# A change to a kernel

A Trainium2 kernel in raw Bass. Each change is traced through the code before it is run; then its result is given, and at the end why.

## The inputs

The reference program's inputs, by name, type and shape:

~~~text
x: float32 [3327, 256]
adj: float32 [3327, 3327]
L0_gnn_W: float32 [256, 256]
L0_gnn_a: float32 [512, 1]
L0_gnn_wtrans: float32 [512, 256]
L1_gnn_W: float32 [256, 256]
L1_gnn_b: float32 [256]
L2_gnn_weight: float32 [256, 256]
L3_gnn_t: float32 [1]
L3_gnn_weight: float32 [256, 256]
~~~

## The kernel

This version passes the check below. Parts that the changes do not touch are left out, as marked.

~~~python
from contextlib import ExitStack
import numpy as np
import concourse.bass as bass
from concourse import mybir
P = 128
F32 = mybir.dt.float32
F16 = mybir.dt.float16
F8 = mybir.dt.float8e4
U8 = mybir.dt.uint8
I32 = mybir.dt.int32
ALU = mybir.AluOpType
ACT = mybir.ActivationFunctionType
AX = mybir.AxisListType
N, F = 3327, 256
TILES = -(-N // P)
NP = TILES * P
PAIRS = TILES // 2
FB = F // P
# ... lines 19 to 25 left out
def general_program(nc, io, prefix="g_"):
    adj, adj_t, w_att_t, a_vec, wtrans, w1, b1, w2_t, t3, w3, out = (
        io[n] for n in ("adj", "adj_t", "w_att_t", "a_vec", "wtrans", "w1", "b1", "w2_t", "t3", "w3", "out"))
    with ExitStack() as ctx:
        def sb(name, shape, dt=F32):
            return ctx.enter_context(nc.sbuf_tensor(prefix + name, shape, dt))
        def ps(name):
            return ctx.enter_context(nc.psum_tensor(prefix + name, [P, 512], F32))
        def sem(name):
            return ctx.enter_context(nc.semaphore(prefix + name))
        xs = sb("xs", [P, TILES, F])
        h = sb("h", [P, TILES, F])
        ident = sb("ident", [P, P])
        ones = sb("ones", [P, P])
        w_att_sb = sb("w_att_sb", [P, FB, F])
        a_sb = sb("a_sb", [P, 2, FB])
# ... lines 42 to 46 left out
        wa = sb("wa", [P, 2, F])
        s_col = sb("s_col", [P, TILES])
        t_nodes = sb("t_nodes", [P, TILES])
# ... lines 50 to 55 left out
        rstd = sb("rstd", [P, TILES])
# ... lines 57 to 67 left out
        yt_sb = sb("yt_sb", [P, 2 * F])
# ... lines 69 to 72 left out
        ep = [ps(f"ep{i}") for i in range(2)]
# ... lines 74 to 76 left out
        wa_done = sem("wa_done")
# ... lines 78 to 133 left out
                    def step(inst, n):
                        inst.then_inc(lv, 1)
                        v.wait_ge(lv, n + 1)
                        return n + 1
# ... lines 138 to 216 left out
        elu = sem("elu")
        NG = len(GROUPS)
        VT = 17
        with nc.Block() as block:
# ... lines 221 to 236 left out
                        def step(inst, n):
                            inst.then_inc(vq, 1)
                            v.wait_ge(vq, base + n)
# ... lines 240 to 291 left out
            def _(pe):
                pe.nop().then_inc(tpd, 1)
                pe.nop().then_inc(ypd, 1)
                with pe.Fori(0, PAIRS) as k:
                    for p in range(2):
# ... lines 297 to 313 left out
                        for c in range(2 * FB):
                            tr = pe.transpose(ep[0][:, c * P:(c + 1) * P], y_sb[:, c * P:(c + 1) * P], ident[:])
                        tr.then_inc(epd, 1)
                        pe.wait_ge(epc, t + 1)
                        for c in range(2 * FB):
                            mm = pe.matmul(op[0][:, 0:F], yt_sb[:, c * P:(c + 1) * P], wtrans_sb[:, c, :],
                                           start=(c == 0), stop=(c == 2 * FB - 1))
                        mm.then_inc(opd, 1)
        def graph_layer(layer):
# ... lines 323 to 330 left out
            with nc.Block() as block:
# ... lines 332 to 339 left out
                def _(pe):
                    for p in range(2):
                        pe.nop().then_inc(y_done[p], 1)
                    with pe.Fori(0, PAIRS) as k:
                        for p in range(2):
# ... lines 345 to 347 left out
                            for j in range(TILES):
                                mm = pe.matmul(yp[p][:, 0:F], abuf[:, p, j * P:(j + 1) * P], h[:, j, :],
# ... lines 350 to 352 left out
                            for c in range(FB):
                                tr = pe.transpose(ep[p][:, c * P:(c + 1) * P], y_sb[:, p * F + c * P:p * F + (c + 1) * P], ident[:])
                            tr.then_inc(zt_done, 1)
                            pe.wait_ge(zt_here, t + 1)
                            for c in range(FB):
                                mm = pe.matmul(op[p][:, 0:F], yt_sb[:, p * F + c * P:p * F + (c + 1) * P], w_sb[layer][:, c, :],
# ... lines 359 to 401 left out
        with nc.Block() as block:
            @block.sync
            def _(sp):
                full = (TILES - 1) * P
                sp.dma_start(out[0:full, :].rearrange("(t p) f -> p t f", p=P), xs[:, 0:TILES - 1, :]).then_inc(stored, 16)
                sp.dma_start(out[full:N, :], xs[0:N - full, TILES - 1, :]).then_inc(stored, 16)
                sp.wait_ge(stored, 32)
def fast_program(nc, io, general, prefix="f_"):
    with ExitStack() as ctx:
        def sb(name, shape, dt=F32):
            return ctx.enter_context(nc.sbuf_tensor(prefix + name, shape, dt))
        def sem(name):
            return ctx.enter_context(nc.semaphore(prefix + name))
        HALF = TILES // 2
        HW = HALF * P
        UB = 4
        xs = sb("xs", [P, TILES, F])
        ident = sb("ident", [P, P])
        ones = sb("ones", [P, P])
        w_att_sb = sb("w_att_sb", [P, FB, F])
        a_sb = sb("a_sb", [P, 2, FB])
        wtrans_sb = sb("wtrans_sb", [P, 2 * FB, F])
        w_sb = {l: sb(f"w{l}_sb", [P, FB, F]) for l in (1, 2, 3)}
        b_row = sb("b_row", [P, F])
        t_col = sb("t_col", [P, 1])
# ... lines 427 to 440 stand in the diff
        t_nodes = sb("t_nodes", [P, TILES])
        s_rows = sb("s_rows", [TILES, P])
        ext = sb("ext", [P, 2])
# ... lines 444 to 450 left out
        neg_mean = sb("neg_mean", [P, TILES])
# ... lines 452 to 454 left out
        dinv, rstd = root[:, 0, :], root[:, 1, :]
# ... lines 456 to 458 left out
        bad = sb("bad", [P, 2 * TILES])
        flags = sb("flags", [P, 4])
        ubuf = sb("ubuf", [P, UB, F])
# ... lines 462 to 465 left out
        tb = sb("tb", [P, 2 * F])
        y_sb = sb("y_sb", [P, 2, 2 * F])
        quad = y_sb[:].rearrange("p r (b f) -> p (r b) f", b=2)
        yt_sb = sb("yt_sb", [P, 2 * F])
        ex = sb("ex", [P, F])
        w_res = sb("w_res", [P, F])
# ... lines 472 to 479 left out
        bank_a = [ps(f"bank_a{p}") for p in range(2)]
        bank_b = [ps(f"bank_b{p}") for p in range(2)]
        bank_c = [ps(f"bank_c{p}") for p in range(2)]
        ep, op = ps("ep"), ps("op")
# ... lines 484 to 489 left out
        w_here = sem("w_here")
# ... lines 491 to 494 left out
        wa_done = sem("wa_done")
        mean_done = sem("mean_done")
        cen = sem("cen")
# ... lines 498 to 503 stand in the diff
        s_stored = sem("s_stored")
        extd = sem("extd")
        expd = sem("expd")
        xlo = sem("xlo")
        xhi = sem("xhi")
        ud = sem("ud")
        adj_here = [sem(f"adj_here{i}") for i in range(2)]
        s_here = [sem(f"s_here{i}") for i in range(2)]
        cast_done = sem("cast_done")
        check_done = sem("check_done")
        a8_stored = [sem(f"a8_stored{i}") for i in range(2)]
        score_done = sem("score_done")
        masks_done = sem("masks_done")
        main_done = sem("main_done")
# ... lines 518 to 545 left out
        vp = sem("vp")
# ... lines 547 to 551 left out
        XCH = [(0, 6), (6, 14), (14, 20), (20, 26)]
        X1_RUNS = [(0, 10), (10, 14), (14, TILES - 2), (TILES - 2, TILES - 1), (TILES - 1, TILES)]
        LN0 = [(0, XCH[2][1]), (XCH[2][1], TILES)]
        LN1 = [(0, TILES - 2), (TILES - 2, TILES - 1), (TILES - 1, TILES)]
# ... lines 556 to 561 stand in the diff
                pair(k, False)
        with nc.Block() as block:
            @block.sync
            def _(sp):
                def wait(signal, value):
                    sp.wait_ge(signal, value)
                    if not isinstance(value, int):
                        sp.sem_inc(waited, 1)
                for c, (j0, j1) in enumerate(XCH):
                    sp.dma_start(xs[:, j0:j1, :], io["x"][:, j0:j1, :]).then_inc(x_here[c], 16)
                def load_half(t, hf):
                    sp.dma_start(adj32[:, hf, :], adj_t[bass.ds(t * P, P), hf * HW:(hf + 1) * HW])\
                      .then_inc(adj_here[hf], 16)
                def load_s(t, p):
                    sp.dma_start(s_tile[:, p, :], s_dram[bass.ds(t, 1), :].broadcast_to([P, P])).then_inc(s_here[p], 16)
                def pair(k, first):
                    for p in range(2):
                        t = 2 * k + p
                        for hf in range(2):
                            if not (first and p == 0):
                                wait(cast_done, 2 * t + hf - 1)
                                wait(check_done, 2 * t + hf - 1)
                            load_half(t, hf)
                        if first and p == 0:
                            wait(st_done, 2)
                            sp.dma_start(s_dram, s_rows[:]).then_inc(s_stored, 16)
                            wait(s_stored, 16)
                        if not first:
                            wait(score_done, 2 * t - 2)
                        load_s(t, p)
                        if not (first and p == 0):
                            wait(cast_done, 2 * t)
                            sp.dma_start(a8_dram[bass.ds(t - 1, 1), :, :].rearrange("a p c -> p (a c)"),
                                         a8[:, 1 - p, :].bitcast(U8)).then_inc(a8_stored[1 - p], 16)
                in_pairs(sp, pair)
                wait(cast_done, 2 * TILES)
                sp.dma_start(a8_dram[TILES - 1], a8[:, 1, :].bitcast(U8)).then_inc(a8_stored[1], 16)
# ... lines 599 to 631 left out
                for p in range(2):
                    wait(stored[p], 16 * PAIRS)
            @block.gpsimd
            def _(g):
                g.memset(minus_half[:], -0.5).then_inc(always, 1)
                g.wait_ge(always, 1)
                def inverse_root(lo, hi, which, turn):
                    g.wait_ge(ln, turn)
                    g.tensor_tensor(root[:, which, lo:hi], base[:, which, lo:hi], minus_half[:, which, lo:hi], ALU.pow)\
# ... lines 641 to 646 stand in the diff
                    for side in range(2):
                        g.tensor_tensor(xh[1, 0][:, bass.ds(j, 1), side * F:(side + 1) * F], ubuf[:, p:p + 1, :],
                                        colx[:, 1, side:side + 1, bass.ds(j, 1)].broadcast_to([P, 1, F]), ALU.mult)\
                         .then_inc(xhp, 1)
                with g.Fori(0, UB_ROUNDS) as k:
# ... lines 652 to 670 left out
            def _(a):
                def settle():
                    a.sem_inc(waited, 1)
                a.dma_start(w_att_sb[:], io["w_att_t"].rearrange("(c p) f -> p c f", p=P)).then_inc(w_here, 16)
                a.dma_start(a_sb[:], io["a_vec"].rearrange("p (s c) -> p s c", s=2)).then_inc(w_here, 16)
                a.dma_start(ident[:], io["ident"]).then_inc(w_here, 16)
                a.dma_start(wtrans_sb[:], io["wtrans"].rearrange("(c p) f -> p c f", p=P)).then_inc(late_here, 16)
                for layer, w in ((1, "w1"), (2, "w2_t"), (3, "w3")):
# ... lines 679 to 705 stand in the diff
                        a.activation(xh[0, 0][:, bass.ds(j, 1), s * F:(s + 1) * F], ubuf[:, p:p + 1, :], ACT.Copy,
                                     scale=colx[:, 0, s, bass.ds(j, 1)]).then_inc(xhi, 1)
                a.wait_ge(expd, 2)
# ... lines 709 to 712 left out
                def x0_step(j, p):
                    a.wait_ge(xlo, 4 * (j - UB) + 4)
# ... lines 715 to 722 left out
                x0_high(TILES - 1, (TILES - 1) % UB)
                a.wait_ge(extd, 3)
                a.activation(fac[:].rearrange("p t g -> p g t"), farg[:], ACT.Exp).then_inc(expd, 1)
# ... lines 726 to 734 stand in the diff
                    a.wait_ge(small, A_STEPS * t + A_STEPS)
# ... lines 736 to 754 stand in the diff
                        a.wait_ge(scale_done, 1 + max(0, run - 2))
                    for j in range(lo, hi + 1):
                        if j < hi:
# ... lines 758 to 762 left out
                        if j > lo:
                            b = j - 1
                            a.wait_ge(ud, TILES + b + 1)
                            a.wait_ge(freed, b + 1)
# ... lines 767 to 778 left out
                for layer in L:
                    def product(t, p):
                        a.wait_ge(mm_done[layer], t + 1)
                        if layer == 2:
                            a.activation(y_sb[:, p, 0:F], bank_a[p][:, 0:F], ACT.Copy).then_inc(z_done[2], 1)
# ... lines 784 to 787 left out
                    def turned(t):
                        a.wait_ge(zt_psum[layer], t + 1)
                        a.activation(yt_sb[:, 0:F], ep[:, 0:F], ACT.Copy).then_inc(zt_done[layer], 1)
                    def pair(k, first):
                        for p in range(2):
                            t = 2 * k + p
                            if not (first and p == 0):
                                turned(t - 1)
                            product(t, p)
# ... lines 797 to 799 left out
            def _(pe):
                def settle():
                    pe.sem_inc(waited, 1)
                pe.wait_ge(vp, 1)
                with pe.Fori(0, 12):
                    for _ in range(2):
                        pe.matmul(bank_b[0][:, 0:P], ones[:], ones[:], start=True, stop=True)
                pe.wait_ge(w_here, 48)
                for f in range(FB):
                    for c in range(FB):
# ... lines 810 to 835 stand in the diff
                pe.matmul(op[:, 0:2 * P], ones[:], y_sb[:, 0, 0:2 * P], start=True, stop=True).then_inc(extd, 1)
                def turn(t, p, done, ready, blocks, per=1):
                    pe.wait_ge(ready, per * t + per)
                    for c in range(blocks):
                        tr = pe.transpose(ep[:, c * P:(c + 1) * P], y_sb[:, p, c * P:(c + 1) * P], ident[:])
                    tr.then_inc(done, 1)
                def project(t, w, blocks, turned, done):
                    pe.wait_ge(turned, t + 1)
                    for c in range(blocks):
                        mm = pe.matmul(op[:, 0:F], yt_sb[:, c * P:(c + 1) * P], w[:, c, :],
                                       start=(c == 0), stop=(c == blocks - 1))
                    mm.then_inc(done, 1)
                def attention_epilogue(t, p, part, first=False):
                    if part == 0:
                        turn(t, p, yt_psum, y_done, 2 * FB, 2)
                    else:
                        if first:
                            pe.wait_ge(late_here, 16 * 6)
                        else:
# ... lines 855 to 887 stand in the diff
                    if part == 0:
                        turn(t, p, zt_psum[layer], z_done[layer], FB)
                    else:
                        if first and layer == 1:
                            pe.wait_ge(x_done, TILES)
                        elif first:
# ... lines 894 to 897 left out
                for layer in L:
# ... lines 899 to 903 left out
                    def tile(q, p, r, n):
# ... lines 905 to 909 left out
                        for j in range(TILES):
                            if j in (10, 20):
                                layer_epilogue(layer, t - 1, 1 - p, (10, 20).index(j))
                            mm = block(j, p, r)
                        mm.then_inc(mm_done[layer], 1)
                    at = {(0, 18): 0, (1, 4): 1} if layer < 3 else {(0, 12): 0, (0, 22): 1}
# ... lines 916 to 937 left out
                    if layer == 1:
                        pe.wait_ge(flagd, 1)
                        pe.matmul(bank_c[0][:, 0:1], ones[:], flags[:, 3:4], start=True, stop=True).then_inc(flagd, 1)
# ... lines 941 to 945 left out
            def _(v):
                def settle():
                    v.sem_inc(waited, 1)
                v.memset(ones[:], 1.0).then_inc(vp, 1)
                v.memset(dcol[:], 1.0).then_inc(vp, 1)
                def chain(sem, n):
                    count = [n]
                    def step(inst):
                        inst.then_inc(sem, 1)
                        count[0] += 1
                        v.wait_ge(sem, count[0])
                    return step
                def means(step, lo, hi):
                    step(v.tensor_tensor(mean[:, lo:hi], stats[:, lo:hi, 1], stats[:, lo:hi, 4], ALU.add))
                    step(v.tensor_scalar(neg_mean[:, lo:hi], mean[:, lo:hi], -0.5, None, ALU.mult))
                def variances(step, lo, hi):
                    far, var = apart[:, lo:hi], base[:, 1, lo:hi]
                    step(v.tensor_tensor(far, stats[:, lo:hi, 1], stats[:, lo:hi, 4], ALU.subtract))
                    step(v.scalar_tensor_tensor(far, far, 0.25, far, ALU.mult, ALU.mult))
# ... lines 965 to 975 stand in the diff
                    for j in range(j0, j1):
                        v.bn_stats(stats[:, j, :], xs[:, j, :]).then_inc(vst, 1)
                    v.wait_ge(vst, j1)
# ... lines 979 to 1000 stand in the diff
                step(v.tensor_scalar(y_sb[:, 0, P:2 * P], ident[:], ext[:, 1:2], None, ALU.mult))
                v.wait_ge(extd, 1)
                step(v.tensor_reduce(ext[:, 0:1], op[:, 0:P], AX.X, ALU.max))
                step(v.tensor_reduce(ext[:, 1:2], op[:, P:2 * P], AX.X, ALU.min))
                for g, rate in enumerate((1.0, ALPHA)):
                    step(v.tensor_scalar(colx[:, g, 0, :], t_nodes[:], ext[:, 0:1], rate, ALU.subtract, ALU.mult))
                    last = v.tensor_scalar(colx[:, g, 1, :], t_nodes[:], ext[:, 1:2], -rate, ALU.subtract, ALU.mult)
                    if g == 0:
                        step(last)
                last.then_inc(extd, 1)
# ... lines 1011 to 1013 left out
                v.wait_ge(vp, WA_COPIED)
                step(v.tensor_copy(dcol[:, :, :, 0:2], cview))
                step(v.tensor_tensor(dcol[:, :, :, 2:4], cview, dcol[:, :, :, 0:2], ALU.subtract))
# ... lines 1017 to 1049 stand in the diff
                            v.wait_ge((xhi, xhp)[g], 2 * j + side + 1)
                            cols = slice(side * F, (side + 1) * F)
                            v.scalar_tensor_tensor(xh[g, 1][:, bass.ds(j, 1), cols], ubuf[:, p:p + 1, :],
                                                   colx[:, g, side, bass.ds(j, 1)], xh[g, 0][:, bass.ds(j, 1), cols],
                                                   ALU.mult, ALU.subtract).then_inc(xlo, 1)
                with v.Fori(0, UB_ROUNDS) as k:
# ... lines 1056 to 1066 left out
                v.tensor_scalar(farg[:, 3, :], farg[:, 3, :], SPREAD - 1.0, None, ALU.min).then_inc(extd, 1)
                v.wait_ge(late_here, 96)
                v.wait_ge(xlo, 4 * TILES)
# ... lines 1070 to 1077 left out
                def combine(t, p):
                    n = A_STEPS * t
                    v.wait_ge(main_done, t + 1)
                    cs = csb[:]
                    v.tensor_copy(cs, bank_c[p][:, 0:10].rearrange("p (g c) -> p g c", g=2)).then_inc(small, 1)
                    v.wait_ge(small, n + 1)
                    v.tensor_tensor(dsum[:].rearrange("p (g s) -> p g s", g=2), csb[:, :, 0:2], csb[:, :, 2:4], ALU.add).then_inc(small, 1)
                    v.tensor_tensor(rowsum[:, bass.ds(t, 1)], csb[:, 0, 4:5], csb[:, 1, 4:5], ALU.add).then_inc(small, 1)
                    v.wait_ge(small, n + 2)
                    f = fac[:, bass.ds(t, 1), :].rearrange("p a g -> p (a g)")
                    v.tensor_tensor(dsum[:], dsum[:], f, ALU.mult).then_inc(small, 1)
                    v.wait_ge(small, n + 4)
                    v.scalar_tensor_tensor(den[:], dsum[:, 0:2], TINY, dsum[:, 2:4], ALU.max, ALU.add).then_inc(small, 1)
                    v.wait_ge(small, n + 5)
                    v.reciprocal(den[:], den[:]).then_inc(small, 1)
                    v.wait_ge(small, n + 6)
                    v.tensor_tensor(rfac[:, p, :].rearrange("p (g s) -> p g s", g=2), f.rearrange("p (g s) -> p g s", g=2),
                                    den[:].rearrange("p (a s) -> p a s", a=1).broadcast_to([P, 2, 2]), ALU.mult).then_inc(small, 1)
                    v.wait_ge(small, n + 7)
                    for s in range(2):
                        v.wait_ge(tb_done, 2 * t + s + 1)
                        cols = slice(s * F, (s + 1) * F)
                        v.scalar_tensor_tensor(y_sb[:, p, cols], bank_a[p][:, cols], rfac[:, p, s:s + 1], tb[:, cols],
                                               ALU.mult, ALU.add).then_inc(y_done, 1)
                def elu(t):
                    xt = xs[:, bass.ds(t, 1), :].rearrange("p a f -> p (a f)")
                    v.wait_ge(ex_done, t + 1)
                    v.scalar_tensor_tensor(w_res[:], op[:, 0:F], 0.0, xt, ALU.max, ALU.add).then_inc(xc, 1)
                    v.tensor_scalar(ex[:], ex[:], 1.0, -1.0, ALU.min, ALU.add).then_inc(xc, 1)
                    v.wait_ge(xc, 3 * t + 2)
                    v.tensor_tensor(xt, ex[:], w_res[:], ALU.add).then_inc(x_done, 1)
# ... lines 1109 to 1123 stand in the diff
                    means(ln_step, lo, hi)
                    ln_step(v.tensor_scalar(base[:, 0, lo:hi], rowsum[:, lo:hi], 1.0, None, ALU.max))
                    ln_step(v.tensor_scalar(has_one[:, lo:hi], rowsum[:, lo:hi], 0.0, 1.0 / SCALE, ALU.is_gt, ALU.mult))
                    variances(ln_step, lo, hi)
                def row_scales(run):
                    lo, hi = LN1[run]
# ... lines 1130 to 1134 left out
                def low1(lo, hi):
                    for j in range(lo, hi):
                        v.wait_ge(xhi, 2 * TILES + j + 1)
                        v.scalar_tensor_tensor(x_layer[1][:, j:j + 1, F:2 * F], ubuf[:, j % UB:j % UB + 1, :],
# ... lines 1139 to 1151 stand in the diff
                combine(TILES - 2, 0)
                row_scales(0)
                low1(0, X1_RUNS[1][1])
                elu(TILES - 2)
# ... lines 1156 to 1166 left out
                v.tensor_reduce(flags[:, 0:1], bad[:], AX.X, ALU.add).then_inc(flc, 1)
                v.tensor_scalar(farg[:, 0, :], rowsum[:], 0.0, None, ALU.is_le).then_inc(flc, 1)
                v.tensor_scalar(flags[:, 2:3], ext[:, 0:1], ext[:, 1:2], SPREAD - 2.0, ALU.subtract, ALU.is_gt).then_inc(flc, 1)
# ... lines 1170 to 1173 left out
                v.nop().then_inc(flagd, 1)
                for layer in L:
                    def product(t, p):
# ... lines 1177 to 1182 left out
                        else:
                            hi = x_layer[3][:, bass.ds(t, 1), 0:F].rearrange("p a f -> p (a f)")
                            lo = x_layer[3][:, bass.ds(t, 1), F:2 * F].rearrange("p a f -> p (a f)")
                            v.scalar_tensor_tensor(z, y, t_scaled[:], tl, ALU.mult, ALU.add).then_inc(zc[3], 1)
                            v.wait_ge(zc[3], 2 * t + 1)
                            v.scalar_tensor_tensor(z, hi, omt_scaled[:], z, ALU.mult, ALU.add).then_inc(zc[3], 1)
# ... lines 1189 to 1231 left out
                    def pair(k, first):
                        for p in range(2):
                            t = 2 * k + p
                            if layer != 2:
                                product(t, p)
                            if not (first and p == 0):
                                update(t - 1, 1 - p, k if p else k - 1, first)
                            if layer == 2 and not first:
                                norm(t - 2, p)
# ... lines 1241 to 1282 left out
~~~

## The check

Each version is built for the chip and then run in the instruction-level simulator with its race detector on. The run must end, and the outputs must be finite and agree with the reference within bounds. A version can fail by a data race, a semaphore race, a deadlock, NaN or inf, wrong values, a read of memory that it has not written, or a refusal by the build. The simulator fills memory that was never written with NaN and refuses most reads of bytes that still belong to an earlier tile.

## Change 1, to the kernel above

~~~diff
--- before.py
+++ after.py
@@ -427,14 +427,17 @@
         t_scaled = sb("t_scaled", [P, 1])
         omt_scaled = sb("omt_scaled", [P, 1])
         wa = sb("wa", [P, FB, 2])
+        dots = sb("dots", [P, TILES, 2])
         xh = {(g, part): sb(f"x{g}_{part}", [P, TILES, 2 * F], F16) for g in range(2) for part in range(2)}
         x_layer = {1: xh[0, 0], 2: xh[0, 1], 3: xh[1, 0]}
+        first_scores = xh[1, 1][:].rearrange("p j c -> p (j c)").bitcast(F32).rearrange("p (q c) -> p q c", q=4)
         dcol = sb("dcol", [P, TILES, 2, 5], F16)
         adj32 = sb("adj32", [P, 2, HW])
         a8 = sb("a8", [P, 2, NP], F8)
         a8_pair = adj32[:].rearrange("p r c -> p (r c)").bitcast(F8).rearrange("p (r w c) -> p r w c", r=2, w=2)
         above = sb("above", [P, 2, NP], F8)
         below = sb("below", [P, 2, NP], F8)
+        wa_rows = above[:].rearrange("p r c -> p (r c)").bitcast(F32)[:, 0:2 * F].rearrange("p (s f) -> p s f", s=2)
         score = sb("score", [P, HW])
         s_tile = sb("s_tile", [P, 2, P])
         s_col = sb("s_col", [P, TILES])
@@ -498,6 +501,10 @@
         turned_x = sem("turned_x")
         copied_x = sem("copied_x")
         dot = sem("dot")
+        dve_dot = sem("dve_dot")
+        rep_done = sem("rep_done")
+        half_main = sem("half_main")
+        pool_score = sem("pool_score")
         freed = sem("freed")
         dotd = sem("dotd")
         st_done = sem("st_done")
@@ -556,6 +563,15 @@
         A_STEPS = 7
         UB_ROUNDS = TILES // UB
         WA_COPIED = 3
+        PE_PAIRS = [0, 1, 3, 4, 7, 8, 10]
+        DVE_PAIRS = [m for m in range(PAIRS) if m not in PE_PAIRS]
+        def pair_slots(m):
+            buffer, n = (quad, PE_PAIRS.index(m)) if m in PE_PAIRS else (ubuf[:], DVE_PAIRS.index(m))
+            return buffer[:, 2 * (n % 2):2 * (n % 2) + 2, :]
+        def add_scores(eng, o, p, hf):
+            tj = t_nodes[:, hf * HALF:(hf + 1) * HALF].rearrange("p (j a) -> p j a", a=1).broadcast_to([P, HALF, P])
+            si = s_tile[:, p:p + 1, :].broadcast_to([P, HALF, P])
+            return eng.tensor_tensor(o.rearrange("p (j i) -> p j i", j=HALF), tj, si, ALU.add)
         def in_pairs(eng, pair):
             pair(0, True)
             with eng.Fori(1, PAIRS) as k:
@@ -641,6 +657,11 @@
                      .then_inc(powd, 1)
                 for n, (lo, hi) in enumerate(LN0):
                     inverse_root(lo, hi, slice(1, 2), n + 1)
+                g.wait_ge(extd, 2)
+                for t in range(2):
+                    g.wait_ge(s_here[t], 16)
+                    for hf in range(2):
+                        add_scores(g, first_scores[:, 2 * t + hf, :], t, hf).then_inc(pool_score, 1)
                 def x0_block(j, p):
                     g.wait_ge(ud, j + 1)
                     g.sem_inc(waited, 1)
@@ -679,27 +700,48 @@
                     a.dma_start(w_sb[layer][:], io[w].rearrange("(c p) f -> p c f", p=P)).then_inc(late_here, 16)
                 a.dma_start(b_row[:], io["b1"].rearrange("(a f) -> a f", a=1).broadcast_to([P, F])).then_inc(late_here, 16)
                 a.dma_start(t_col[:], io["t3"].rearrange("(a f) -> a f", a=1).broadcast_to([P, 1])).then_inc(late_here, 16)
-                def cast(t, p, pair_k, first):
-                    for hf in range(2):
-                        a.wait_ge(adj_here[hf], 16 * t + 16)
-                        if hf == 0 and not first:
-                            a.wait_ge(a8_stored[p], 16 * pair_k)
-                            a.wait_ge(masks_done, 4 * t - 4)
-                        settle()
-                        a.activation(a8[:, p, hf * HW:(hf + 1) * HW], adj32[:, hf, :], ACT.Copy, saturate=False).then_inc(cast_done, 1)
+                def cast(t, p, k, hf):
+                    a.wait_ge(adj_here[hf], 16 * t + 16)
+                    if hf == 0 and k is not None:
+                        a.wait_ge(a8_stored[p], 16 * k)
+                        a.wait_ge(masks_done, 4 * t - 4)
+                    settle()
+                    a.activation(a8[:, p, hf * HW:(hf + 1) * HW], adj32[:, hf, :], ACT.Copy, saturate=False)\
+                     .then_inc(cast_done, 1)
                 def centre(block, p, done):
                     a.activation(ubuf[:, p:p + 1, :], xs[:, block, :], ACT.Relu, bias=neg_mean[:, block]).then_inc(done, 1)
+                def copy_turned(m):
+                    if m in PE_PAIRS:
+                        n = PE_PAIRS.index(m)
+                        a.wait_ge(turned_x, n + 1)
+                        if n >= 2:
+                            a.wait_ge(dot, n - 1)
+                        a.activation((tb, yt_sb)[n % 2][:], (ep, bank_a[0])[n % 2][:], ACT.Copy).then_inc(copied_x, 1)
                 for c, (j0, j1) in enumerate(XCH):
                     a.wait_ge(mean_done, c + 1)
-                    for j in range(j0, j1):
-                        if j >= 4 and j % 2 == 0:
-                            a.wait_ge(turned_x, j // 2 - 1)
-                        a.activation(quad[:, j % 4, :], xs[:, j, :], ACT.Relu, bias=neg_mean[:, j:j + 1]).then_inc(cen, 1)
+                    for m in range(j0 // 2, j1 // 2):
+                        if m in PE_PAIRS[2:]:
+                            a.wait_ge(turned_x, PE_PAIRS.index(m) - 1)
+                        if m in DVE_PAIRS[2:]:
+                            a.wait_ge(dve_dot, 4 * DVE_PAIRS.index(m) - 4)
+                        for b in range(2):
+                            j = 2 * m + b
+                            a.activation(pair_slots(m)[:, b, :], xs[:, j, :], ACT.Relu, bias=neg_mean[:, j:j + 1])\
+                             .then_inc(cen, 1)
+                        if m > j0 // 2:
+                            copy_turned(m - 1)
+                    copy_turned(j1 // 2 - 1)
+                    if c == 0:
+                        a.wait_ge(wa_done, 2)
+                        a.activation(wa_rows.rearrange("p s f -> p (s f)"), bank_b[0][:], ACT.Copy).then_inc(wa_done, 1)
                 a.wait_ge(st_done, 1)
                 a.activation(s_rows[:], ep[0:TILES, 0:P], ACT.Copy).then_inc(st_done, 1)
-                cast(0, 0, 0, True)
+                cast(0, 0, None, 0)
+                cast(0, 0, None, 1)
                 a.wait_ge(extd, 2)
                 a.activation(colf[:], colx[:], ACT.Exp).then_inc(expd, 1)
+                cast(1, 1, None, 0)
+                cast(1, 1, None, 1)
                 def x0_high(j, p):
                     a.wait_ge(ud, j + 1)
                     for s in range(2):
@@ -726,9 +768,9 @@
                 def turn_copy(t):
                     a.wait_ge(yt_psum, t + 1)
                     a.activation(yt_sb[:], ep[:], ACT.Copy).then_inc(yt_done, 1)
-                def elu_exp(t, first=False):
+                def elu_exp(t):
                     a.wait_ge(o_done, t + 1)
-                    if not first:
+                    if not isinstance(t, int) or t > 0:
                         a.wait_ge(x_done, t)
                     a.activation(ex[:], op[:, 0:F], ACT.Exp).then_inc(ex_done, 1)
                 def below_part(t, p):
@@ -736,19 +778,20 @@
                     for s in range(2):
                         a.activation(tb[:, s * F:(s + 1) * F], bank_b[p][:, s * F:(s + 1) * F], ACT.Copy,
                                      scale=rfac[:, p, 2 + s:3 + s]).then_inc(tb_done, 1)
-                def pair(k, first):
-                    for p in range(2):
-                        t = 2 * k + p
-                        if not (first and p == 0):
-                            cast(t, p, k, first)
-                        if not first:
-                            turn_copy(t - 2)
-                            elu_exp(t - 2, False)
-                        if not (first and p == 0):
-                            below_part(t - 1, 1 - p)
-                pair(0, True)
-                with a.Fori(1, PAIRS) as k:
-                    pair(k, False)
+                def steady(t, p, k, last=False):
+                    cast(t, p, k, 1)
+                    turn_copy(t - 2)
+                    elu_exp(t - 2)
+                    below_part(t - 1, 1 - p)
+                    if not last:
+                        cast(t + 1, 1 - p, k if p == 0 else k + 1, 0)
+                cast(2, 0, 1, 0)
+                below_part(0, 0)
+                with a.Fori(1, PAIRS - 1) as k:
+                    for p in range(2):
+                        steady(2 * k + p, p, k)
+                for p in range(2):
+                    steady(TILES - 2 + p, p, PAIRS - 1, p == 1)
                 def x1_run(run):
                     lo, hi = X1_RUNS[run]
                     if run in (0, 3, 4):
@@ -810,26 +853,38 @@
                         mm = pe.matmul(bank_c[0][:, 2 * f:2 * f + 2], w_att_sb[:, c, f * P:(f + 1) * P], a_sb[:, :, c],
                                        start=(c == 0), stop=(c == FB - 1))
                 mm.then_inc(wa_done, 1)
-                for m in range(PAIRS + 1):
-                    if m < PAIRS:
-                        pe.wait_ge(cen, 2 * m + 2)
-                        if m >= 2:
-                            pe.wait_ge(copied_x, m - 1)
-                        for c in range(2 * FB):
-                            tr = pe.transpose((ep, bank_a[0])[m % 2][:, c * P:(c + 1) * P],
-                                              quad[:, (2 * m + c // FB) % 4, c % FB * P:(c % FB + 1) * P], ident[:])
-                        tr.then_inc(turned_x, 1)
-                    if m == 0:
-                        pe.wait_ge(vp, WA_COPIED)
-                    else:
-                        pe.wait_ge(copied_x, m)
-                        for b in range(2):
-                            for c in range(FB):
-                                n = b * FB + c
-                                mm = pe.matmul(op[:, 4 * m - 4 + 2 * b:4 * m - 2 + 2 * b],
-                                               (tb, yt_sb)[(m - 1) % 2][:, n * P:(n + 1) * P], wa[:, c, :],
-                                               start=(c == 0), stop=(c == FB - 1))
-                        mm.then_inc(dot, 1)
+                def turn_pair(n):
+                    m = PE_PAIRS[n]
+                    pe.wait_ge(cen, 2 * m + 2)
+                    if n >= 2:
+                        pe.wait_ge(copied_x, n - 1)
+                    for c in range(2 * FB):
+                        tr = pe.transpose((ep, bank_a[0])[n % 2][:, c * P:(c + 1) * P],
+                                          pair_slots(m)[:, c // FB, c % FB * P:(c % FB + 1) * P], ident[:])
+                    tr.then_inc(turned_x, 1)
+                def multiply_pair(n):
+                    m = PE_PAIRS[n]
+                    pe.wait_ge(copied_x, n + 1)
+                    for b in range(2):
+                        j = 2 * m + b
+                        for c in range(FB):
+                            at = (b * FB + c) * P
+                            mm = pe.matmul(op[:, 2 * j:2 * j + 2], (tb, yt_sb)[n % 2][:, at:at + P], wa[:, c, :],
+                                           start=(c == 0), stop=(c == FB - 1))
+                    mm.then_inc(dot, 1)
+                turn_pair(0)
+                pe.wait_ge(rep_done, 4)
+                rep = score[:, 0:2 * FB * P].rearrange("p (s c m) -> p s c m", s=2, c=FB)
+                for s in range(2):
+                    for c in range(FB):
+                        mm = pe.matmul(bank_b[0][:, s * F:(s + 1) * F], rep[:, s, c, :], w_att_sb[:, c, :],
+                                       start=(c == 0), stop=(c == FB - 1))
+                mm.then_inc(wa_done, 1)
+                pe.wait_ge(vp, WA_COPIED)
+                for n in range(1, len(PE_PAIRS)):
+                    turn_pair(n)
+                    multiply_pair(n - 1)
+                multiply_pair(len(PE_PAIRS) - 1)
                 pe.wait_ge(dotd, 1)
                 pe.transpose(ep[0:TILES, 0:P], s_col[:], ident[:]).then_inc(st_done, 1)
                 pe.wait_ge(dotd, 6)
@@ -855,33 +910,45 @@
                             pe.wait_ge(xc, 3 * t - 1)
                             pe.wait_ge(ex_done, t)
                         project(t, wtrans_sb, 2 * FB, yt_done, o_done)
-                def main(t, p, k, first, last=False):
+                def main_block(p, j, last=False):
+                    lo, hi = j * P, (j + 1) * P
+                    for g, (mask, bank) in enumerate(((above, bank_a[p]), (below, bank_b[p]))):
+                        mm = pe.matmul(bank[:], mask[:, p, lo:hi], xh[g, 0][:, j, :], start=(j == 0), stop=False)
+                        if last and g == 0:
+                            mm.then_inc(freed, 1)
+                        pe.matmul(bank[:], mask[:, p, lo:hi], xh[g, 1][:, j, :], start=False, stop=(j == TILES - 1))
+                        mm = pe.matmul(bank_c[p][:, 5 * g:5 * g + 5], mask[:, p, lo:hi], dcol[:, j, g, :],
+                                       start=(j == 0 and g == 0), stop=(j == TILES - 1), skip_group_check=True)
+                    return mm
+                def main(t, p, epilogues, last=False):
                     for j in range(TILES):
                         if j % HALF == 0:
                             pe.wait_ge(masks_done, 4 * t + 2 * (j // HALF) + 2)
-                            if j == 0 and not first:
+                            if j == 0:
                                 pe.wait_ge(y_done, 2 * t - 2)
                             settle()
-                        if first and p == 0:
-                            pe.wait_ge(xlo, 4 * j + 4)
-                        if not (first and p == 0) and j in (8, 14):
-                            attention_epilogue(t - 1, 1 - p, (8, 14).index(j), first and p == 1)
-                        lo, hi = j * P, (j + 1) * P
-                        for g, (mask, bank) in enumerate(((above, bank_a[p]), (below, bank_b[p]))):
-                            mm = pe.matmul(bank[:], mask[:, p, lo:hi], xh[g, 0][:, j, :], start=(j == 0), stop=False)
-                            if last and g == 0:
-                                mm.then_inc(freed, 1)
-                            pe.matmul(bank[:], mask[:, p, lo:hi], xh[g, 1][:, j, :], start=False, stop=(j == TILES - 1))
-                            mm = pe.matmul(bank_c[p][:, 5 * g:5 * g + 5], mask[:, p, lo:hi], dcol[:, j, g, :],
-                                           start=(j == 0 and g == 0), stop=(j == TILES - 1), skip_group_check=True)
+                        if j in epilogues:
+                            back, part, first = epilogues[j]
+                            attention_epilogue(t - back, p if back == 2 else 1 - p, part, first)
+                        mm = main_block(p, j, last)
                     mm.then_inc(main_done, 1)
+                pe.wait_ge(masks_done, 8)
+                for j in range(TILES):
+                    pe.wait_ge(xlo, 4 * j + 4)
+                    for p in range(2):
+                        mm = main_block(p, j)
+                        if j == TILES - 1:
+                            mm.then_inc(main_done, 1)
+                        elif j == HALF - 1 and p == 0:
+                            mm.then_inc(half_main, 1)
+                main(2, 0, {4: (2, 0, False), 9: (2, 1, True), 16: (1, 0, False), 21: (1, 1, False)})
+                steady = {8: (1, 0, False), 14: (1, 1, False)}
+                main(3, 1, steady)
+                with pe.Fori(2, PAIRS - 1) as k:
+                    for p in range(2):
+                        main(2 * k + p, p, steady)
                 for p in range(2):
-                    main(p, p, 0, True)
-                with pe.Fori(1, PAIRS - 1) as k:
-                    for p in range(2):
-                        main(2 * k + p, p, k, False)
-                for p in range(2):
-                    main(TILES - 2 + p, p, PAIRS - 1, False, p == 1)
+                    main(TILES - 2 + p, p, steady, p == 1)
                 def last_epilogue(part):
                     attention_epilogue(TILES - 1, 1, part)
                 def layer_epilogue(layer, t, p, part, first=False):
@@ -965,11 +1032,16 @@
                     step(v.tensor_tensor(var, stats[:, lo:hi, 2], stats[:, lo:hi, 5], ALU.add))
                     step(v.scalar_tensor_tensor(var, var, 1.0 / F, far, ALU.mult, ALU.add))
                     v.tensor_scalar(var, var, EPS, None, ALU.add).then_inc(ln, 1)
-                def copy_turned(m):
-                    v.wait_ge(turned_x, m + 1)
-                    if m >= 2:
-                        v.wait_ge(dot, m - 1)
-                    v.tensor_copy((tb, yt_sb)[m % 2][:], (ep, bank_a[0])[m % 2][:]).then_inc(copied_x, 1)
+                def dot_products(m):
+                    for b in range(2):
+                        v.wait_ge(cen, 2 * m + b + 1)
+                        for s in range(2):
+                            n = 4 * DVE_PAIRS.index(m) + 2 * b + s
+                            if n >= 2:
+                                v.wait_ge(dve_dot, n - 1)
+                            v.scalar_tensor_tensor((ex, w_res)[s][:], pair_slots(m)[:, b, :], 1.0, wa_rows[:, s, :],
+                                                   ALU.mult, ALU.mult, accum_out=dots[:, 2 * m + b, s:s + 1])\
+                             .then_inc(dve_dot, 1)
                 stat_step = chain(vs, 0)
                 for c, (j0, j1) in enumerate(XCH):
                     v.wait_ge(x_here[c], 16)
@@ -979,22 +1051,34 @@
                     means(stat_step, j0, j1)
                     v.nop().then_inc(mean_done, 1)
                     if c == 0:
+                        v.wait_ge(w_here, 48)
+                        v.wait_ge(vp, 1)
+                        rep = score[:, 0:2 * FB * P].rearrange("p (s c m) -> p s c m", s=2, c=FB)
+                        for s in range(2):
+                            for f in range(FB):
+                                v.tensor_scalar(rep[:, s, f, :], ones[:], a_sb[:, s, f:f + 1], None, ALU.mult)\
+                                 .then_inc(rep_done, 1)
                         v.wait_ge(wa_done, 1)
                         v.tensor_copy(wa[:], bank_c[0][:, 0:2 * FB].rearrange("p (c s) -> p c s", s=2)).then_inc(vp, 1)
-                    else:
-                        p0, p1 = XCH[c - 1]
-                        for m in range(p0 // 2, p1 // 2):
-                            copy_turned(m)
+                    if c == 1:
+                        v.wait_ge(wa_done, 3)
                     if c >= 2:
                         variances(stat_step, *LN0[c - 2])
-                for m in range(XCH[-1][0] // 2, PAIRS):
-                    copy_turned(m)
-                v.wait_ge(dot, PAIRS)
+                    for m in DVE_PAIRS:
+                        if c > 0 and XCH[c - 1][0] <= 2 * m < XCH[c - 1][1]:
+                            dot_products(m)
+                for m in DVE_PAIRS:
+                    if 2 * m >= XCH[-1][0]:
+                        dot_products(m)
+                v.wait_ge(dot, len(PE_PAIRS))
+                for m in PE_PAIRS:
+                    v.tensor_copy(dots[:, 2 * m:2 * m + 2, :], op[:, 4 * m:4 * m + 4].rearrange("p (j s) -> p j s", s=2))\
+                     .then_inc(dve_dot, 1)
+                v.wait_ge(dve_dot, 4 * len(DVE_PAIRS) + len(PE_PAIRS))
                 v.wait_ge(powd, 2)
-                dots = op[:, 0:2 * TILES].rearrange("p (j s) -> p s j", s=2)
-                v.tensor_tensor(s_col[:], dots[:, 0, :], rstd, ALU.mult).then_inc(dotd, 1)
+                v.tensor_tensor(s_col[:], dots[:, :, 0], rstd, ALU.mult).then_inc(dotd, 1)
                 step = chain(dotd, 1)
-                step(v.tensor_tensor(t_nodes[:], dots[:, 1, :], rstd, ALU.mult))
+                step(v.tensor_tensor(t_nodes[:], dots[:, :, 1], rstd, ALU.mult))
                 step(v.tensor_reduce(ext[:, 0:1], t_nodes[:], AX.X, ALU.max))
                 step(v.tensor_reduce(ext[:, 1:2], t_nodes[:], AX.X, ALU.min))
                 step(v.tensor_scalar(y_sb[:, 0, 0:P], ident[:], ext[:, 0:1], None, ALU.mult))
@@ -1017,33 +1101,45 @@
                 step(v.tensor_tensor(colx[:].rearrange("p g s t -> p (g s) t"), colx[:].rearrange("p g s t -> p (g s) t"),
                                      rstd.rearrange("p (a t) -> p a t", a=1).broadcast_to([P, 4, TILES]), ALU.mult))
                 v.nop().then_inc(expd, 1)
-                def prepare(t, p, k, first):
+                def split_adj(t, p, hf, scores):
+                    part = slice(hf * HW, (hf + 1) * HW)
+                    v.scalar_tensor_tensor(above[:, p, part], scores, 0.0, a8[:, p, part], ALU.is_gt, ALU.mult,
+                                           saturate=False).then_inc(masks_done, 1)
+                    v.scalar_tensor_tensor(below[:, p, part], scores, 0.0, a8[:, p, part], ALU.is_le, ALU.mult,
+                                           saturate=False).then_inc(masks_done, 1)
+                def check_adj(q, hf):
+                    a32 = adj32[:, hf, :]
+                    v.scalar_tensor_tensor(score[:], a32, 0.0, a32, ALU.is_gt, ALU.not_equal,
+                                           accum_out=bad[:, bass.ds(q, 1)]).then_inc(check_done, 1)
+                def prepare(t, p, k, hf, masks_free=None):
+                    q = 2 * t + hf
+                    v.wait_ge(adj_here[hf], 16 * t + 16)
+                    v.wait_ge(masks_done, 2 * q)
+                    check_adj(q, hf)
+                    v.wait_ge(check_done, q + 1)
+                    if hf == 0:
+                        v.wait_ge(s_here[p], 16 * k + 16)
+                    add_scores(v, score[:], p, hf).then_inc(score_done, 1)
+                    v.wait_ge(score_done, q + 1)
+                    v.wait_ge(cast_done, q + 1)
+                    if masks_free:
+                        v.wait_ge(*masks_free)
+                    elif hf == 0:
+                        v.wait_ge(main_done, t - 1)
+                    settle()
+                    split_adj(t, p, hf, score[:])
+                for t in range(2):
                     for hf in range(2):
                         q = 2 * t + hf
                         v.wait_ge(adj_here[hf], 16 * t + 16)
-                        if not (first and p == 0 and hf == 0):
-                            v.wait_ge(masks_done, 2 * q)
-                        a32 = adj32[:, hf, :]
-                        v.scalar_tensor_tensor(score[:], a32, 0.0, a32, ALU.is_gt, ALU.not_equal,
-                                               accum_out=bad[:, bass.ds(q, 1)]).then_inc(check_done, 1)
-                        v.wait_ge(check_done, q + 1)
-                        if hf == 0:
-                            v.wait_ge(s_here[p], 16 * k + 16)
-                        tj = t_nodes[:, hf * HALF:(hf + 1) * HALF].rearrange("p (j a) -> p j a", a=1).broadcast_to([P, HALF, P])
-                        si = s_tile[:, p:p + 1, :].broadcast_to([P, HALF, P])
-                        v.tensor_tensor(score[:].rearrange("p (j i) -> p j i", j=HALF), tj, si, ALU.add)\
-                         .then_inc(score_done, 1)
-                        v.wait_ge(score_done, q + 1)
+                        if q:
+                            v.wait_ge(check_done, q)
+                        check_adj(q, hf)
+                        v.wait_ge(pool_score, q + 1)
+                        v.nop().then_inc(score_done, 1)
                         v.wait_ge(cast_done, q + 1)
-                        if hf == 0 and not first:
-                            v.wait_ge(main_done, t - 1)
-                        settle()
-                        part = slice(hf * HW, (hf + 1) * HW)
-                        v.scalar_tensor_tensor(above[:, p, part], score[:], 0.0, a8[:, p, part], ALU.is_gt, ALU.mult,
-                                               saturate=False).then_inc(masks_done, 1)
-                        v.scalar_tensor_tensor(below[:, p, part], score[:], 0.0, a8[:, p, part], ALU.is_le, ALU.mult,
-                                               saturate=False).then_inc(masks_done, 1)
-                prepare(0, 0, 0, True)
+                        split_adj(t, t, hf, first_scores[:, q, :])
+                v.wait_ge(masks_done, 8)
                 def low_parts(j, p):
                     for g in range(2):
                         for side in range(2):
@@ -1109,15 +1205,6 @@
                     v.wait_ge(x_done, t + 1)
                     settle()
                     v.bn_stats(stats[:, bass.ds(t, 1), :], xs[:, bass.ds(t, 1), :]).then_inc(xc, 1)
-                def pair(k, first):
-                    for p in range(2):
-                        t = 2 * k + p
-                        if not (first and p == 0):
-                            prepare(t, p, k, first)
-                        if not first:
-                            elu(t - 2)
-                        if not (first and p == 0):
-                            combine(t - 1, 1 - p)
                 ln_step = chain(lnv, 0)
                 def row_sizes(run):
                     lo, hi = LN1[run]
@@ -1139,13 +1226,19 @@
                                                colx[:, 0, 0, j:j + 1], x_layer[1][:, j:j + 1, 0:F],
                                                ALU.mult, ALU.subtract).then_inc(x_ready[1], 1)
                 v.wait_ge(expd, 3)
-                pair(0, True)
+                v.wait_ge(check_done, 4)
+                prepare(2, 0, 1, 0, (half_main, 1))
+                combine(0, 0)
+                def steady(t, p, k):
+                    prepare(t, p, k, 1)
+                    elu(t - 2)
+                    combine(t - 1, 1 - p)
+                    prepare(t + 1, 1 - p, k if p == 0 else k + 1, 0)
                 with v.Fori(1, PAIRS - 1) as k:
-                    pair(k, False)
-                prepare(TILES - 2, 0, PAIRS - 1, False)
-                elu(TILES - 4)
-                combine(TILES - 3, 1)
-                prepare(TILES - 1, 1, PAIRS - 1, False)
+                    for p in range(2):
+                        steady(2 * k + p, p, k)
+                steady(TILES - 2, 0, PAIRS - 1)
+                prepare(TILES - 1, 1, PAIRS - 1, 1)
                 elu(TILES - 3)
                 v.wait_ge(xc, 3 * (TILES - 2))
                 row_sizes(0)
~~~

### Trace

1. Inventory in diff order.
 - Buffers: `dots`; `first_scores` (f32 view of `xh[1,1]`); `wa_rows` (f32 view of `above`).
 - Semaphores `dve_dot`, `rep_done`, `half_main`, `pool_score`; the PE_PAIRS/DVE_PAIRS split; `add_scores`.
 - Pool: four score adds before `x0_block`.
 - ACT: `cast` per half, `copy_turned` moved here, `wa_rows` copy, reordered steady loop.
 - PE: `turn_pair`/`multiply_pair`, replicated product into `bank_b[0]`, tiles 0 and 1 fused, epilogue tables.
 - DVE: `dot_products`, rep writes in `score`, `dots` gathering, first four masks from Pool scores, `prepare` per half.

2. Shapes. TILES=26, HALF=13, HW=1664, NP=3328. `xh[1,1]` has 26*512 f16 = 26624 bytes = 6656 f32 = 4*1664, which fits `q=4`. `above` has 6656 bytes = 1664 f32; 512 are used (2048 bytes of row 0). `rep` takes 512 of 1664 words of `score`. DVE_PAIRS = [2,5,6,9,11,12]. Growth is 208 bytes; the omitted declarations prevent a full total.

3. Replicated product. Output row m, column f = sum over c,k of a[k,s,c]*w_att[k,c,f], the same sum as `wa`, one copy per partition. `start=(c == 0)` of s=1 clears bits only after the s=0 group has stopped, so its data stay. DVE waits `w_here` 48 and `vp` 1 before reading `a_sb` and `ones`. PE waits `rep_done` 4. `wa_done` goes 1 (PE), 2 (PE), 3 (ACT); DVE waits 1, ACT 2, DVE 3 at c=1. The later write of `score` by `check_adj` is therefore behind PE's read of rep.

4. Could startup lock? PE does `turn_pair(0)` (cen 2, from ACT after mean_done 1), then rep_done 4 from DVE, then vp 3. DVE at c=0 needs only wa_done 1, already issued by PE. ACT's `copy_turned(1)` needs turned_x 2, which PE gives after vp 3. Then wa_done 2 is already on the way. No cycle.

5. Slot reuse in the pair pipeline.
 - m=3 (n=2) waits turned_x 1 before overwriting quad slots 0,1. `copy_turned(3)` waits turned_x 3 and dot 1 before rewriting `tb`. PE order turn(1), multiply(0), turn(2) supplies these. turn(2) waits copied_x 1 before rewriting `ep`.
 - m=6 (index 2) waits dve_dot 4, after pair 2's products; DVE computes those after mean_done 2 and cen 6.
 - m=12 (index 5) waits dve_dot 16, i.e. pair 9, which DVE performs at c=3 after publishing mean_done 4.
 - m=10 (n=6) waits turned_x 5; its copy waits dot 5, produced between turn(5) and turn(6).
 `cen` rises in j order, so `2*m+b+1` names the right block.

6. `ex`/`w_res` as scratch: product n waits dve_dot n-1, hence product n-2, the earlier user of that buffer, is complete. Gather: dot 7, seven copies, then `4*6+7 = 31`, exactly every increment. `op[:, 4m:4m+4]` holds columns 2j,2j+1 for j=2m,2m+1, matching the `dots` layout. PE rewrites `op` only after dotd 6. The f32 product and sum over 256 columns is the same quantity as before.

7. Does any mask overwrite `wa_rows` early? `above` is first written by `split_adj`, after DVE's wait for 31. Does Pool's write of `first_scores` meet other data in `xh[1,1]`? The printed writer is `low_parts` on DVE, after `masks_done` 8, so every read of the scores has finished by then.

8. Pool operands: both SBUF f32. `extd` 2 follows `t_nodes`; `s_here[t]` 16 covers `s_tile`. SP issues `load_s(1,1)` after cast_done 2 and check_done 2. DVE's second check needs pool_score 1 only, and Pool produces q=0,1 from `s_here[0]`. ACT's cast(1) follows colf, which DVE needs first. No lock. The score_done nop follows the pool_score wait, so SP's `load_s(2,0)` at score_done 2 follows Pool's reads of row 0. A nop increment would not show completion of an engine op, but here completion comes from the wait before it.

9. First checks: `check_adj` q rewrites `score` after `check_done` q; the first masks do not read `score`. `v.wait_ge(check_done, 4)` precedes `prepare(2)`. The x0 centres rewrite `ubuf` after ACT's extd 2 and expd 2, thus after the DVE products.

10. Fused tiles 0 and 1: PE waits masks_done 8 and xlo 4j+4 per block. Banks a,b,c of p=0 and p=1 are distinct. half_main is raised by the last matmul of p=0, j=12; MATMULs complete in program order, as the Trainium skill's TensorE page states. All reads of row 0 columns 0:1664 are then done, and `prepare(2,...,0,(half_main,1))` writes only those. Could `prepare(2,0,1,1)` overwrite the second half early, having no main_done wait? `combine(0, 0)` before it waits main_done 1. Later hf=1 calls follow their own hf=0 wait for main_done t-1.

11. Casts. cast(2,hf0): adj_here[0] 48, a8_stored[0] 16, masks_done 4: tile 0 stored and masked. cast(3,hf0), k=1: stored[1] 16, masks 8. From p=1, k+1: tile 2k+2 waits stored[0] 16(k+1), tile 2k stored. All match.

12. Tile 2 by hand.
 - PE j=0: masks 10, y_done 2 from combine(0).
 - j=4 turns tile 0.
 - j=9 needs yt_done 1: ACT steady(2) casts (2,hf1), whose load needs cast/check 4, and copies.
 - j=13 needs masks 12: DVE prepare(2,hf1) stands ahead of elu(0).
 - elu(0) needs o_done 1 from j=9; combine(1) then gives y_done 4 for j=16.
 - j=21 needs yt_done 2: ACT finishes below_part(1) and cast(3,hf0), then cast(3,hf1), whose load needs check_done 6 from prepare(2,hf1); turn_copy(1) follows. It also needs xc 2 and ex_done 1, both from tile 0.
 No cycle.

13. Tile 3: j=8 needs y_done 6 from combine(2) after elu(1), whose o_done 2 came at j=21. j=14 needs yt_done 3 from ACT steady(4); cast(4,hf1) needs check_done 8 from prepare(3,hf1), done before elu(1). The pattern repeats per tile. `tb` is rewritten by below_part(t-1) after turn_copy(t-2), whose yt_psum implies y_done of t-2. `yt_sb` is rewritten after elu_exp of the preceding tile saw o_done. `x_done` wait at t=0 inside the loop is for 0, already met.

14. End: DVE loop ends with prepare(24,hf0); steady(24) does 24/hf1, elu(22), combine(23), 25/hf0; then 25/hf1 and elu(23). ACT casts total 52 = 2*TILES, as SP's last wait asks. PE covers 2, 3, 4..23, 24, 25, with `freed` only on tile 25. Later ACT callers of `elu_exp` are in left-out lines.

15. Forecast: no fault is found. The riskiest new access is the mask write of tile 2 while PE still reads tile 0's second half, closed by `prepare(2, 0, 1, 0, (half_main, 1))` and the wait in `combine(0, 0)`. The remaining risk is in unseen lines. The version should pass.

Verdict before the run: it passes the check (chance of passing: 86 in 100).

### Result

The version passed the check.

## Why change 1 passed

A near version deadlocked:

~~~text
DeadlockException: Deadlock detected!
simulate(): machine quiescent with 10 timeline(s) still parked — deadlock:
  Core 0: DVE waits for ACT, ACT waits for DVE.
  The program has branches, so an instruction said to be still to come may never run.
  Core 0: DVE is stuck at I-4043 (EventSemaphore, just before kernel.py:1098): f_cast_done (Sem134) is 4 and must be >= 5. ACT I-868 (Activation, kernel.py:710) would add 1, but comes 8 instructions after I-845, where ACT is stuck; 3 more instructions would add to it.
[cut]
~~~

From that version to this one (the hunks that bear on the fault; one other is left out):

~~~diff
--- before.py
+++ after.py
@@ -701,12 +701,12 @@
                 a.dma_start(b_row[:], io["b1"].rearrange("(a f) -> a f", a=1).broadcast_to([P, F])).then_inc(late_here, 16)
                 a.dma_start(t_col[:], io["t3"].rearrange("(a f) -> a f", a=1).broadcast_to([P, 1])).then_inc(late_here, 16)
-                def cast(t, p, pair_k, first):
-                    for hf in range(2):
-                        a.wait_ge(adj_here[hf], 16 * t + 16)
-                        if hf == 0 and not first:
-                            a.wait_ge(a8_stored[p], 16 * pair_k)
-                            a.wait_ge(masks_done, 4 * t - 4)
-                        settle()
-                        a.activation(a8[:, p, hf * HW:(hf + 1) * HW], adj32[:, hf, :], ACT.Copy, saturate=False).then_inc(cast_done, 1)
+                def cast(t, p, k, hf):
+                    a.wait_ge(adj_here[hf], 16 * t + 16)
+                    if hf == 0 and k is not None:
+                        a.wait_ge(a8_stored[p], 16 * k)
+                        a.wait_ge(masks_done, 4 * t - 4)
+                    settle()
+                    a.activation(a8[:, p, hf * HW:(hf + 1) * HW], adj32[:, hf, :], ACT.Copy, saturate=False)\
+                     .then_inc(cast_done, 1)
                 def centre(block, p, done):
                     a.activation(ubuf[:, p:p + 1, :], xs[:, block, :], ACT.Relu, bias=neg_mean[:, block]).then_inc(done, 1)
@@ -777,12 +779,18 @@
                         a.activation(tb[:, s * F:(s + 1) * F], bank_b[p][:, s * F:(s + 1) * F], ACT.Copy,
                                      scale=rfac[:, p, 2 + s:3 + s]).then_inc(tb_done, 1)
+                def steady(t, p, k, last=False):
+                    cast(t, p, k, 1)
+                    turn_copy(t - 2)
+                    elu_exp(t - 2)
+                    below_part(t - 1, 1 - p)
+                    if not last:
+                        cast(t + 1, 1 - p, k if p == 0 else k + 1, 0)
+                cast(2, 0, 1, 0)
                 below_part(0, 0)
-                with a.Fori(1, PAIRS) as k:
-                    for p in range(2):
-                        t = 2 * k + p
-                        cast(t, p, k, False)
-                        turn_copy(t - 2)
-                        elu_exp(t - 2)
-                        below_part(t - 1, 1 - p)
+                with a.Fori(1, PAIRS - 1) as k:
+                    for p in range(2):
+                        steady(2 * k + p, p, k)
+                for p in range(2):
+                    steady(TILES - 2 + p, p, PAIRS - 1, p == 1)
                 def x1_run(run):
                     lo, hi = X1_RUNS[run]
~~~

The place most likely to break is the handoff of tile 2's first half between ACT and DVE. DVE runs `prepare(2, 0, 1, 0, (half_main, 1))` before `combine(0, 0)`. With q=4 that call stops at `v.wait_ge(cast_done, q + 1)`, which is 5. The four opening casts give 4.

ACT's `below_part(0, 0)` waits `small` for 7, and only `combine(0, 0)` supplies those increments. The fifth cast must therefore stand before it, and `cast(2, 0, 1, 0)` does. Its own waits are 48 on `adj_here[0]`, 16 on `a8_stored[0]` and 4 on `masks_done`. Earlier work meets all three: the load needs `cast_done` and `check_done` at 3.

The near version ran `below_part(0, 0)` first and kept tile 2's casts inside the loop. Its message shows this: DVE stuck with `f_cast_done` at 4, needing 5, and I-868 lying 8 instructions after I-845, where ACT was stuck. The message does not name ACT's wait; likely it is the one on `small`.

In the loop both engines keep one order: half 1 of tile t, the epilogue work, then half 0 of t+1. The rule comes from the code: each in-order stream must issue what the other needs before its own dependent wait.

On a chip. No chip run of this version is shown, and a pass in the simulator leaves that open.

The trace in hindsight. The forecast was right. Steps 12 and 13 did most of the deciding, following ACT, DVE and PE through tiles 2 and 3; the recounts (31 on `dve_dot`, masks 10 and 12, `check_done` 6 and 8, 52 casts) hold.

The trace missed one check. Step 11 gives the waits of cast(2,hf0) as 48, 16 and 4. No step sets its place before `below_part(0, 0)` against DVE's need for `cast_done` 5 ahead of `combine(0, 0)`. Step 15 named the mask write of tile 2 as riskiest, which is a different hazard in the same call.

Step 9 (the order of `ubuf` writes) and step 14 (later `elu_exp` callers) rested partly on left-out lines. The pass settles these for the simulator, along with the space total left open in step 2.

To carry over. When work for the next tile is moved ahead of the current epilogue on one engine, list both engines' prologue in issue order. Check that each increment the moved work waits for is issued before the other engine's wait on that epilogue.
